# Filler matmuls on the tensor engine between the end of routing and the first expert group

A Trainium2 kernel in raw Bass, reviewed for correctness before it was run.

## The reference

~~~python
import numpy as np
import jax
import jax.numpy as jnp
def _softmax(x, axis=-1):
    return jax.nn.softmax(x, axis=axis)
def _gelu(x):
    return jax.nn.gelu(x, approximate=True)
def _silu(x):
    return jax.nn.silu(x)
def _sigmoid(x):
    return jax.nn.sigmoid(x)
def _layernorm(x, axis=-1, eps=1e-05):
    m = jnp.mean(x, axis=axis, keepdims=True)
    v = jnp.var(x, axis=axis, keepdims=True)
    return (x - m) / jnp.sqrt(v + eps)
def _scatter_add(tgt, idx, src, axis=0):
    return tgt.at[idx].add(src)
def _segment_sum(src, seg, n):
    return jax.ops.segment_sum(src, seg, n)
kernel_name = 'mk_prb_d1_jaxref_r8_c2b5ee'
def setup_inputs(seed: int=0):
    np.random.seed(seed)
    _w = jnp.asarray
    def _L0_attn_setup():
        import jax, jax.numpy as jnp
        import numpy as np
        D_MODEL = 128
        NUM_HEADS = 16
        DEPTH = D_MODEL // NUM_HEADS
        EPS_LN = 0.001
        EPS_QK = 1e-06
        def _split_heads(t):
            B, L, _ = t.shape
            return t.reshape(B, L, NUM_HEADS, DEPTH).transpose(0, 2, 1, 3)
        def _forward(x, Wq, bq, Wk, bk, Wv, bv, Wq2, bq2, Wk2, bk2, Wv2, bv2, Wo, bo, gamma, beta):
            B, L, _ = x.shape
            q = x @ Wq + bq
            k = x @ Wk + bk
            v = x @ Wv + bv
            q = _split_heads(q @ Wq2 + bq2)
            k = _split_heads(k @ Wk2 + bk2)
            v = _split_heads(v @ Wv2 + bv2)
            q = jax.nn.elu(q) + 1.0
            k = jax.nn.elu(k) + 1.0
            S = jnp.einsum('bhld,bhle->bhde', k, q)
            out = jnp.einsum('bhmd,bhde->bhme', v, S)
            qks = jnp.einsum('bhld,bhld->bhl', q, k) + EPS_QK
            out = out / qks[..., None]
            out = out.transpose(0, 2, 1, 3).reshape(B, L, D_MODEL)
            out = out @ Wo + bo
            y = x + out
            mu = jnp.mean(y, axis=-1, keepdims=True)
            var = jnp.var(y, axis=-1, keepdims=True)
            return gamma * (y - mu) * jax.lax.rsqrt(var + EPS_LN) + beta
        key = jax.random.key(seed)
        ks = jax.random.split(key, 16)
        s = 1.0 / np.sqrt(D_MODEL)
        def W(k):
            return jax.random.normal(k, (D_MODEL, D_MODEL), jnp.float32) * s
        def b(k):
            return jnp.zeros((D_MODEL,), jnp.float32)
        return {'x': jax.random.normal(ks[0], (4, 512, D_MODEL), jnp.float32), 'Wq': W(ks[1]), 'bq': b(ks[1]), 'Wk': W(ks[2]), 'bk': b(ks[2]), 'Wv': W(ks[3]), 'bv': b(ks[3]), 'Wq2': W(ks[4]), 'bq2': b(ks[4]), 'Wk2': W(ks[5]), 'bk2': b(ks[5]), 'Wv2': W(ks[6]), 'bv2': b(ks[6]), 'Wo': W(ks[7]), 'bo': b(ks[7]), 'gamma': jnp.ones((D_MODEL,), jnp.float32), 'beta': jnp.zeros((D_MODEL,), jnp.float32)}
    _L0_attn_in = _L0_attn_setup()
    def _L0_ffn_setup():
        import jax, jax.numpy as jnp
        import numpy as np
        TOPK = 8
        NUM_EXPERTS = 64
        FFN = 384
        CAPACITY = 160
        def _swiglu(x, w1, w2):
            h = x @ w1.T
            x1, x2 = jnp.split(h, 2, axis=-1)
            return x1 * jax.nn.silu(x2) @ w2.T
        key = jax.random.key(seed)
        ks = jax.random.split(key, 6)
        B, S, H = (1, 64, 128)
        scale = 0.02
        return {'hidden_states': jax.random.normal(ks[0], (B, S, H), jnp.float32), 'wg': jax.random.normal(ks[1], (NUM_EXPERTS, H), jnp.float32) * scale, 'shared_w1': jax.random.normal(ks[2], (2 * FFN, H), jnp.float32) * scale, 'shared_w2': jax.random.normal(ks[3], (H, FFN), jnp.float32) * scale, 'expert_w1': jax.random.normal(ks[4], (NUM_EXPERTS, 2 * FFN, H), jnp.float32) * scale, 'expert_w2': jax.random.normal(ks[5], (NUM_EXPERTS, H, FFN), jnp.float32) * scale}
    _L0_ffn_in = _L0_ffn_setup()
    _d = {'L0_attn_x': _L0_attn_in['x'], 'L0_attn_Wq': _L0_attn_in['Wq'], 'L0_attn_bq': _L0_attn_in['bq'], 'L0_attn_Wk': _L0_attn_in['Wk'], 'L0_attn_bk': _L0_attn_in['bk'], 'L0_attn_Wv': _L0_attn_in['Wv'], 'L0_attn_bv': _L0_attn_in['bv'], 'L0_attn_Wq2': _L0_attn_in['Wq2'], 'L0_attn_bq2': _L0_attn_in['bq2'], 'L0_attn_Wk2': _L0_attn_in['Wk2'], 'L0_attn_bk2': _L0_attn_in['bk2'], 'L0_attn_Wv2': _L0_attn_in['Wv2'], 'L0_attn_bv2': _L0_attn_in['bv2'], 'L0_attn_Wo': _L0_attn_in['Wo'], 'L0_attn_bo': _L0_attn_in['bo'], 'L0_attn_gamma': _L0_attn_in['gamma'], 'L0_attn_beta': _L0_attn_in['beta'], 'L0_ffn_wg': _L0_ffn_in['wg'], 'L0_ffn_shared_w1': _L0_ffn_in['shared_w1'], 'L0_ffn_shared_w2': _L0_ffn_in['shared_w2'], 'L0_ffn_expert_w1': _L0_ffn_in['expert_w1'], 'L0_ffn_expert_w2': _L0_ffn_in['expert_w2']}
    _x0 = _d['L0_attn_x']
    _d['L0_attn_x'] = jax.random.normal(jax.random.fold_in(jax.random.key(seed), 1), (16, 256, 128), dtype=_x0.dtype)
    del _x0
    return _d
def reference(L0_attn_x, L0_attn_Wq, L0_attn_bq, L0_attn_Wk, L0_attn_bk, L0_attn_Wv, L0_attn_bv, L0_attn_Wq2, L0_attn_bq2, L0_attn_Wk2, L0_attn_bk2, L0_attn_Wv2, L0_attn_bv2, L0_attn_Wo, L0_attn_bo, L0_attn_gamma, L0_attn_beta, L0_ffn_wg, L0_ffn_shared_w1, L0_ffn_shared_w2, L0_ffn_expert_w1, L0_ffn_expert_w2):
    def _L0_attn_ref(x, Wq, bq, Wk, bk, Wv, bv, Wq2, bq2, Wk2, bk2, Wv2, bv2, Wo, bo, gamma, beta):
        import jax, jax.numpy as jnp
        import numpy as np
        D_MODEL = 128
        NUM_HEADS = 16
        DEPTH = D_MODEL // NUM_HEADS
        EPS_LN = 0.001
        EPS_QK = 1e-06
        def _split_heads(t):
            B, L, _ = t.shape
            return t.reshape(B, L, NUM_HEADS, DEPTH).transpose(0, 2, 1, 3)
        def _forward(x, Wq, bq, Wk, bk, Wv, bv, Wq2, bq2, Wk2, bk2, Wv2, bv2, Wo, bo, gamma, beta):
            B, L, _ = x.shape
            q = x @ Wq + bq
            k = x @ Wk + bk
            v = x @ Wv + bv
            q = _split_heads(q @ Wq2 + bq2)
            k = _split_heads(k @ Wk2 + bk2)
            v = _split_heads(v @ Wv2 + bv2)
            q = jax.nn.elu(q) + 1.0
            k = jax.nn.elu(k) + 1.0
            S = jnp.einsum('bhld,bhle->bhde', k, q)
            out = jnp.einsum('bhmd,bhde->bhme', v, S)
            qks = jnp.einsum('bhld,bhld->bhl', q, k) + EPS_QK
            out = out / qks[..., None]
            out = out.transpose(0, 2, 1, 3).reshape(B, L, D_MODEL)
            out = out @ Wo + bo
            y = x + out
            mu = jnp.mean(y, axis=-1, keepdims=True)
            var = jnp.var(y, axis=-1, keepdims=True)
            return gamma * (y - mu) * jax.lax.rsqrt(var + EPS_LN) + beta
        return _forward(x, Wq, bq, Wk, bk, Wv, bv, Wq2, bq2, Wk2, bk2, Wv2, bv2, Wo, bo, gamma, beta)
    def _L0_ffn_ref(hidden_states, wg, shared_w1, shared_w2, expert_w1, expert_w2):
        import jax, jax.numpy as jnp
        import numpy as np
        TOPK = 8
        NUM_EXPERTS = 64
        FFN = 384
        CAPACITY = 160
        def _swiglu(x, w1, w2):
            h = x @ w1.T
            x1, x2 = jnp.split(h, 2, axis=-1)
            return x1 * jax.nn.silu(x2) @ w2.T
        B, S, H = hidden_states.shape
        T = B * S
        x = hidden_states.reshape(T, H)
        shared_out = _swiglu(x, shared_w1, shared_w2)
        logits = x.astype(jnp.float32) @ wg.T
        gates = jax.nn.softmax(logits, axis=-1)
        w_topk, idx_topk = jax.lax.top_k(gates, TOPK)
        denom = jnp.maximum(w_topk.sum(-1, keepdims=True), jnp.finfo(jnp.float32).eps)
        w_topk = w_topk / denom
        A = T * TOPK
        flat_e = idx_topk.reshape(A)
        flat_w = w_topk.reshape(A)
        flat_t = jnp.repeat(jnp.arange(T), TOPK)
        order = jnp.argsort(flat_e)
        se, st, sw = (flat_e[order], flat_t[order], flat_w[order])
        counts = jnp.zeros(NUM_EXPERTS, jnp.int32).at[flat_e].add(1)
        starts = jnp.cumsum(counts) - counts
        rank = jnp.arange(A) - starts[se]
        valid = rank < CAPACITY
        buf = jnp.zeros((NUM_EXPERTS, CAPACITY, H), x.dtype).at[se, rank].set(x[st], mode='drop')
        h = jnp.einsum('ech,efh->ecf', buf, expert_w1)
        x1, x2 = jnp.split(h, 2, axis=-1)
        out = jnp.einsum('ecf,ehf->ech', x1 * jax.nn.silu(x2), expert_w2)
        y = out[se, jnp.clip(rank, 0, CAPACITY - 1)]
        y = jnp.where(valid[:, None], y * sw[:, None].astype(y.dtype), 0.0)
        combined = jnp.zeros((T, H), x.dtype).at[st].add(y)
        return (shared_out + combined).reshape(B, S, H)
    x = L0_attn_x
    xn = _layernorm(x, axis=-1)
    x = x + _L0_attn_ref(xn, L0_attn_Wq, L0_attn_bq, L0_attn_Wk, L0_attn_bk, L0_attn_Wv, L0_attn_bv, L0_attn_Wq2, L0_attn_bq2, L0_attn_Wk2, L0_attn_bk2, L0_attn_Wv2, L0_attn_bv2, L0_attn_Wo, L0_attn_bo, L0_attn_gamma, L0_attn_beta) + _L0_ffn_ref(xn, L0_ffn_wg, L0_ffn_shared_w1, L0_ffn_shared_w2, L0_ffn_expert_w1, L0_ffn_expert_w2)
    return x
_drawn_inputs = setup_inputs
def setup_inputs(seed=0):
    import zlib
    import numpy as np
    out = dict(_drawn_inputs(seed))
    spreads = {'L0_attn_bq': (0.0, 0.8),
     'L0_attn_bk': (0.0, 0.752),
     'L0_attn_bv': (0.0, 0.57),
     'L0_attn_bq2': (0.0, 0.8),
     'L0_attn_bk2': (0.0, 0.8),
     'L0_attn_bv2': (0.0, 0.421),
     'L0_attn_bo': (0.0, 2.0),
     'L0_attn_gamma': (1.0, 0.2),
     'L0_attn_beta': (0.0, 0.655)}
    factors = {'L0_ffn_wg': 8.0,
     'L0_ffn_shared_w1': 8.0,
     'L0_ffn_shared_w2': 8.0,
     'L0_ffn_expert_w1': 8.0,
     'L0_ffn_expert_w2': 8.0}
    for name, (base, spread) in spreads.items():
        noise = np.random.default_rng([zlib.crc32(name.encode()), seed]).standard_normal(out[name].shape)
        drawn = base * np.exp(spread * noise) if base else spread * noise
        out[name] = jnp.asarray(drawn.astype(out[name].dtype))
    for name, factor in factors.items():
        out[name] = (out[name] * factor).astype(out[name].dtype)
    return out
~~~

## The kernel before

This version passed the check below.

Parts that the change does not touch are left out, as marked.

~~~python
import concourse.bass as bass
from concourse import mybir
from contextlib import ExitStack
def at_least(engine, semaphore, count):
    if count > 0:
        engine.wait_ge(semaphore, count)
def block_kernel(nc, x, weights_d, vectors_d, shared_w, expert_w, const_d, out):
    fp32, fp16, bf16, i32 = mybir.dt.float32, mybir.dt.float16, mybir.dt.bfloat16, mybir.dt.int32
    ALU, ACT, AX = mybir.AluOpType, mybir.ActivationFunctionType, mybir.AxisListType
    P = 128
    B, L, D = x.shape
    T = B * L
    NT = T // P
    TB = L // P
    E = expert_w.shape[0]
    M = 4
    NG = E // M
    CAP, TOPK = 160, 8
    REST = CAP - P
    FC = expert_w.shape[2] // P // 3
    ROW = D + E
    H, DH = 16, D // 16
    EPS_LN, EPS_ATT, EPS_QK = 1e-5, 1e-3, 1e-6
    LOW = -3.0e38
    BEHIND = 22
    RB = 4
    NR = NT // RB
    HALF = NT // 2
    WARM = 18
    ROUTED, LATE = 4, 8
    EARLY = NT - NG - LATE
# ... lines 32 to 67 left out
    BY_PE = (4, 5)
    finals = (0, 1, 2, 3, 6, 7, 4, 5)
    QUAD = 4
    ctx = ExitStack()
    with ctx:
        def sb(name, shape, dt=fp32):
            return ctx.enter_context(nc.sbuf_tensor(name, shape, dt))
        def sem(name):
            return ctx.enter_context(nc.semaphore(name))
        def dram(name, shape, dt=fp32):
            return nc.dram_tensor(name, shape, dt, kind="Internal").ap()
# ... lines 79 to 95 left out
        slot = sb("slot", [P, CAP], fp16)
        ones, half = sb("ones", [P, P]), sb("half", [P, 8])
        zeros, betas = sb("zeros", [P, 1024]), sb("betas", [P, 1024])
        wpack = sb("wpack", [P, weights_d.shape[1]])
# ... lines 100 to 141 left out
        with ExitStack() as routing:
            diag = routing.enter_context(nc.sbuf_tensor("diag", [P, NT * (P + 1)], bf16))
            step = routing.enter_context(nc.sbuf_tensor("step", [P, NT, M, NT], bf16))
# ... lines 145 to 157 left out
        bank = [ctx.enter_context(nc.psum_tensor(f"bank{i}", [P, 512], fp32)) for i in range(8)]
        Y, X, A, AQ, AV = bank[3:8]
# ... lines 160 to 209 left out
        def h_view(n, which, width):
            return bank[(2 * n + 2 - which) % 3][:, 0:FC * width].rearrange("p (c n) -> p c n", c=FC)
        N_ACC = -(-((T + P) * D // P) // 1024)
        NA = NT // M
# ... lines 214 to 443 left out
        def _(act):
# ... lines 445 to 514 left out
            def values_copy(a):
                act.wait_ge(v_full, v_at['values', a] + 1)
                if a > 0:
                    act.wait_ge(q_full, q_at['out', a - 1] + 1)
                act.activation(vT[:, :], AV[:, 0:L], ACT.Identity, bias=bvc[:, 0:1]).then_inc(v_done, 1)
            def out_copy(a):
                act.wait_ge(v_full, v_at['out T', a] + 1)
                if a > 0:
                    act.wait_ge(q_full, q_at['project', a - 1] + 1)
                act.activation(oT_s[:, :], AV[:, 0:L], ACT.Copy).then_inc(v_done, 1)
            def attention_std(k):
                end = min(QUAD * (k + 1), B - 1)
# ... lines 527 to 565 left out
            act.wait_ge(within_full, 1)
            act.activation(cum0[:, :], bank[1][:, 0:P], ACT.Copy).then_inc(cum0_done, 1)
            cum_copy(NR - 1)
            silu(('s', 4))
# ... lines 570 to 622 left out
        def _(dve):
            dve.memset(ones[:, :], 1.0).then_inc(ones_set, 1)
            def statistics(r):
                dve.wait_ge(x_in[r], 16)
# ... lines 627 to 681 left out
            def own_counts():
                dve.wait_ge(v_full, v_at['first counts',] + 1)
                dve.tensor_tensor(own[:, :, :], AV[:, 0:2 * E].rearrange("p (k m) -> p k m", m=M),
                                  block4[:, :].unsqueeze(1).to_broadcast([P, 2 * NG, M]), ALU.mult).then_inc(v_done, 1)
                dve.wait_ge(v_done, v_at['first counts',] + 1)
# ... lines 687 to 755 left out
            def rest_repeat(g):
# ... lines 757 to 760 left out
                dve.wait_ge(v_ready, g + 1)
                dve.tensor_scalar(vrep[:, :], ones[:, :], v_rest[:, g:g + 1], None, ALU.mult).then_inc(vrep_ready, 1)
            def rest_same(g):
                dve.wait_ge(a_full, a_at['same', g] + 1)
# ... lines 765 to 776 left out
            def queries_keys(a):
# ... lines 778 to 782 left out
                at_least(dve, eu_ready, a)
                src, done = (bank[2], qk0_done) if a == 0 else (AQ, q_done)
                dve.tensor_tensor(u1[:, :, :], src[:, :].rearrange("p (j n) -> p j n", j=TB),
                                  bqk1[:, :].unsqueeze(1).to_broadcast([P, TB, 2 * D]), ALU.add).then_inc(done, 1)
# ... lines 787 to 803 left out
            def heads(a):
                dve.wait_ge(v_full, v_at['kq', a] + 1)
                if a > 0:
                    dve.wait_ge(q_full, q_at['out', a - 1] + 1)
                dve.tensor_tensor(S_s[:, :].rearrange("p (i d) -> p i d", i=M), AV[:, 0:32].unsqueeze(1).to_broadcast([P, M, 32]),
                                  head.rearrange("p (i d) -> p i d", i=M), ALU.mult).then_inc(v_done, 1)
            def attention_scale(a):
# ... lines 811 to 997 left out
            add_first(6)
            shared_add(29)
            shared_mul(30)
            add_second(0)
            add_second(1)
            shared_add(30)
            shared_mul(31)
            add_second(2)
            add_second(3)
            shared_add(31)
            add_first(7)
            add_second(6)
            add_second(7)
            add_sums(0)
            add_sums(1)
        @block.tensor
        def _(pe):
            def rows_up(r):
                wait_normalised(pe, RB * (r + 1))
                at_least(pe, x_done, x_at['rows', r])
                for j in range(RB):
                    last = pe.transpose(X[:, j * P:(j + 1) * P], xn[:, RB * r + j, :], ident)
                last.then_inc(x_full, 1)
            def logits(r):
                pe.wait_ge(x_done, x_at['rows', r] + 1)
                if r == 0:
                    pe.wait_ge(s_wg, 16)
                at_least(pe, q_done, q_at['logits', r])
                for j in range(RB):
                    t = RB * r + j
                    last = pe.matmul(AQ[:, j * E:(j + 1) * E], xT[:, t * P:(t + 1) * P], wg_s[:, :], start=True, stop=True)
                last.then_inc(q_full, 1)
            def counts(r):
                pe.wait_ge(mask_ready, r + 1)
                if r == 0:
                    pe.wait_ge(cast_done, 1)
                at_least(pe, a_done, a_at['counts', r])
                for j in range(RB):
                    last = pe.matmul(A[0:E, j * P:(j + 1) * P], mask[:, RB * r + j + 1, :], upper[:, :], start=True, stop=True)
                last.then_inc(a_full, 1)
            def first_counts(r):
                pe.wait_ge(diag_ready, max(r - ROUTED + 2, 1))
                if r == 0:
                    pe.wait_ge(step_set, NT + 1)
                for n in range(RB * r, RB * r + RB):
                    first, end = n == 0, n == NT - 1
                    counted = pe.matmul(AV[:, 0:2 * E], step[:, n, :, :].rearrange("p m j -> p (m j)"),
                                        mask[:, n:n + 2, :].rearrange("p n e -> p (n e)"), start=first, stop=end)
                    within = pe.matmul(bank[1][:, 0:P], diag[:, P * n:P * n + P], upper[:, :], start=first, stop=end)
                if r == NR - 1:
                    counted.then_inc(v_full, 1)
                    within.then_inc(within_full, 1)
            def fold_weights():
                pe.wait_ge(y_done, down_at['fold',])
                pe.matmul(Y[:, 0:D], wqT_s, w2_s[:, 0, :], start=True, stop=True)
                pe.matmul(Y[:, D:2 * D], wkT_s, w2_s[:, 1, :], start=True, stop=True)
                pe.matmul(Y[:, 2 * D:3 * D], wvT_s, w2_s[:, 2, :], start=True, stop=True).then_inc(y_full, 1)
            def fold_bias():
                pe.wait_ge(brep_done, 2)
                pe.wait_ge(y_done, down_at['fold bias',])
                for k in range(2):
                    pe.matmul(Y[:, k * D:(k + 1) * D], brep[:, k, :], w2_s[:, k, :], start=True, stop=True)
                pe.matmul(Y[:, 2 * D:2 * D + 1], w2_s[:, 2, :], bcol[:, 2:3], start=True, stop=True).then_inc(y_full, 1)
            def shared_up(s):
                n = up_at['s', s]
                pe.wait_ge(x_done, x_at['rows', s // RB] + 1)
                for half_ in (1, 0):
                    if half_ == 1:
                        at_least(pe, ac_done, n - 1)
                    else:
                        at_least(pe, si_done, n)
                    for c in range(FC):
                        k = half_ * FC + c
                        last = pe.matmul(h_view(n, half_ + 1, P)[:, c, :], shw[:, k * P:(k + 1) * P], xT[:, s * P:(s + 1) * P],
                                         start=True, stop=True)
                    last.then_inc(h2_full if half_ else h1_full, 1)
            def shared_down(s):
                pe.wait_ge(ac_done, up_at['s', s] + 1)
                at_least(pe, y_done, down_at['s', s])
                for c in range(FC):
                    last = pe.matmul(Y[:, 0:P], acs[:, s % 2, c, :], shw[:, (2 * FC + c) * P:(2 * FC + c + 1) * P],
                                     start=(c == 0), stop=(c == FC - 1))
                last.then_inc(y_full, 1)
            def table(q):
                pe.wait_ge(a_done, a_at['table', q])
                if q == 0:
                    pe.wait_ge(cum0_done, 1)
                pe.wait_ge(hot_step, 3 * q + 4)
                if q == 0:
                    for m in range(M):
                        last = pe.matmul(A[:, m * P:(m + 1) * P], ohm[:, m, :], cum0[:, :], start=True, stop=True)
                else:
                    pe.wait_ge(cumB_in[q % 3], 16 * (M + 1) * (q // 3 + (q % 3 > 0)))
                    last = pe.matmul(A[:, :], oh[:, 0:P], cumB[:, q % 3, :, :].rearrange("p m t -> p (m t)"), start=True, stop=True)
                last.then_inc(a_full, 1)
                if q == 0:
                    pe.wait_ge(jb_done, 3)
                pe.wait_ge(x_done, x_at['table', q])
                pe.matmul(X[:, P:P + 8], oh[:, 0:P], jb[:, q, 0:M, :].rearrange("p m a -> p (m a)"), start=True, stop=True)
                rows_ = ohr[:, :, :].rearrange("p m r -> p (m r)")
                within = cum0[:, :] if q == 0 else cumL[:, q % 3, :]
                pe.matmul(X[:, 0:P], rows_, within, start=True, stop=True)
                pe.matmul(X[:, P + 8:P + 10], rows_, jb[:, q, M, :], start=True, stop=True).then_inc(x_full, 1)
            def first_rows(g):
                p = g % 2
                pe.wait_ge(x_done, x_at['first', g])
                for k, m in enumerate((M, 0, 1) if g > 0 else (M, 0)):
                    pe.wait_ge(g_in[p][m], 16 * (g // 2) + 16)
                    last = pe.transpose(X[:, k * P:(k + 1) * P], gath[:, p, m, 0:D], ident)
                last.then_inc(x_full, 1)
            def second_rows():
                pe.wait_ge(x_done, x_at['second', 0])
                pe.wait_ge(g_in[0][1], 16)
                pe.transpose(X[:, 2 * P:3 * P], gath[:, 0, 1, 0:D], ident).then_inc(x_full, 1)
            def pair_rows(g):
                p = g % 2
                pe.wait_ge(x_done, x_at['pair', g])
                for k, m in enumerate((2, 3)):
                    pe.wait_ge(g_in[p][m], 16 * (g // 2) + 16)
                    last = pe.transpose(X[:, k * P:(k + 1) * P], gath[:, p, m, 0:D], ident)
                last.then_inc(x_full, 1)
            def up(g, m):
                p, n = g % 2, up_at['e', g, m]
                rows = ('second', 0) if (g, m) == (0, 1) else ('first', g) if m < 2 else ('pair', g)
                pe.wait_ge(x_done, x_at[rows] + 1)
                if m < 2:
                    pe.wait_ge(xr_done, g + 1)
                pe.wait_ge(w_in[p][m], 16 * (g // 2) + 16)
                for half_ in (1, 0):
                    if half_ == 1:
                        pe.wait_ge(ac_done, n - 1)
                    else:
                        pe.wait_ge(si_done, n)
                    for c in range(FC):
                        k = half_ * FC + c
                        last = pe.matmul(h_view(n, half_ + 1, CAP)[:, c, :], ew[p][m][:, k * P:(k + 1) * P], xe[:, p, m, :],
                                         start=True, stop=True)
                    last.then_inc(h2_full if half_ else h1_full, 1)
            def down(g, m):
                pe.wait_ge(ac_done, up_at['e', g, m] + 1)
                pe.wait_ge(y_done, down_at['e', g, m])
                pe.wait_ge(wd_in[g % 2][m], 16 * (g // 2) + 16)
                for c in range(FC):
                    last = pe.matmul(Y[:, 0:P], ac[:, g % 2, m, c, 0:P], ew[g % 2][m][:, (6 + c) * P:(7 + c) * P],
                                     start=(c == 0), stop=(c == FC - 1))
                last.then_inc(y_full, 1)
            def down_rest(g):
                pe.wait_ge(a_done, a_at['rest', g])
                for c in range(FC):
                    for m in range(M):
                        last = pe.matmul(A[32 * m:32 * m + 32, 0:P], ac[:, g % 2, m, c, P:CAP], ew[g % 2][m][:, (6 + c) * P:(7 + c) * P],
                                         start=(c == 0), stop=(c == FC - 1))
                last.then_inc(a_full, 1)
            def rest_sum(g):
                pe.wait_ge(a_done, a_at['sum', g])
                pe.matmul(A[:, 0:P], eq[:, g % 2, :], ys[:, M, :], start=True, stop=True).then_inc(a_full, 1)
            def rest_turn(g):
                pe.wait_ge(vrep_ready, g + 1)
                pe.wait_ge(a_done, a_at['same', g])
                pe.transpose(A[:, 0:P], vrep[:, :], ident).then_inc(a_full, 1)
            def queries_keys(a):
                if a == 0:
                    pe.wait_ge(y_done, down_at['fold',] + 1)
                    pe.wait_ge(ac_done, ROUTED)
                else:
                    pe.wait_ge(q_done, q_at['qk', a])
                out_, full = (bank[2], qk0_full) if a == 0 else (AQ, q_full)
                for j in range(TB):
                    t = TB * a + j
                    last = pe.matmul(out_[:, j * 2 * D:(j + 1) * 2 * D], xT[:, t * P:(t + 1) * P], wqkv[:, 0:2 * D], start=True, stop=True)
                last.then_inc(full, 1)
            def values(a):
                pe.wait_ge(v_done, v_at['values', a])
                pe.matmul(AV[:, 0:L], wqkv[:, 2 * D:3 * D], xT[:, a * L:(a + 1) * L], start=True, stop=True).then_inc(v_full, 1)
            def keys_queries(a):
                pe.wait_ge(f_ready, a + 1)
                pe.wait_ge(v_done, v_at['kq', a])
                for j in range(TB):
                    for i in range(M):
                        last = pe.matmul(AV[32 * i:32 * i + 32, 0:32], f[:, j, D + 32 * i:D + 32 * i + 32], f[:, j, 32 * i:32 * i + 32],
                                         start=(j == 0), stop=(j == TB - 1))
                last.then_inc(v_full, 1)
            def attention_out(a):
                pe.wait_ge(v_done, v_at['kq', a] + 1)
                pe.wait_ge(q_done, q_at['out', a])
                for j in range(TB):
                    last = pe.matmul(AQ[:, j * D:(j + 1) * D], vT[:, j * P:(j + 1) * P], S_s[:, :], start=True, stop=True)
                last.then_inc(q_full, 1)
            def out_T(a):
                pe.wait_ge(q_done, q_at['out', a] + 1)
                pe.wait_ge(v_done, v_at['out T', a])
                for j in range(TB):
                    last = pe.transpose(AV[:, j * P:(j + 1) * P], o_s[:, j, :], ident)
                last.then_inc(v_full, 1)
            def out_projection(a):
                pe.wait_ge(v_done, v_at['out T', a] + 1)
                pe.wait_ge(q_done, q_at['project', a])
                for j in range(TB):
                    last = pe.matmul(AQ[:, j * D:(j + 1) * D], oT_s[:, j * P:(j + 1) * P], wo_s, start=True, stop=True)
                last.then_inc(q_full, 1)
            pe.wait_ge(ones_set, 1)
            for k in range(WARM):
                pe.matmul(bank[2][:, 0:P], ones[:, :], ones[:, :], start=True, stop=True)
            pe.wait_ge(s_ident, 16)
            rows_up(0)
            for r in range(NR):
                logits(r)
                if r == 0:
                    pe.wait_ge(s_shw, 16)
                if r < ROUTED:
                    shared_up(r)
                if r > 0:
                    counts(r - 1)
                if r + 1 < NR:
                    rows_up(r + 1)
                if r < ROUTED:
                    shared_down(r)
                if r == 4:
                    pe.wait_ge(s_w, 16)
                    fold_weights()
                    first_counts(0)
                if r == 5:
                    fold_bias()
                    first_counts(1)
                    first_counts(2)
                if r == 6:
                    queries_keys(0)
                    first_counts(3)
                    first_counts(4)
                if r == 7:
                    first_counts(5)
                    first_counts(6)
            first_counts(NR - 1)
            counts(NR - 1)
            pe.wait_ge(qk0_done, 1)
            values(0)
            shared_up(4)
            table(0)
            shared_up(5)
            shared_down(4)
            shared_up(6)
            keys_queries(0)
            shared_up(7)
            shared_down(5)
            attention_out(0)
            shared_down(6)
            out_T(0)
            first_rows(0)
            out_projection(0)
            for g in range(NG):
                a = g + 1
                up(g, 0)
                if g == 0:
                    second_rows()
                    shared_down(7)
                    table(1)
                if g > 0:
                    down(g - 1, 3)
                if a < B:
                    queries_keys(a)
                up(g, 1)
                pair_rows(g)
                if g > 0:
                    down_rest(g - 1)
                if a < B:
                    values(a)
                down(g, 0)
                up(g, 2)
                if g > 0:
                    rest_sum(g - 1)
                down(g, 1)
                if a < B:
                    keys_queries(a)
                rest_turn(g)
                if g < NG - 1:
                    shared_up(EARLY + g)
                    attention_out(a)
                if g + 2 < NG:
                    table(g + 2)
                up(g, 3)
                if a < B:
                    out_T(a)
                down(g, 2)
                if g + 1 < NG:
                    first_rows(g + 1)
                    out_projection(a)
                    shared_down(EARLY + g)
            shared_up(EARLY + NG - 1)
            down(NG - 1, 3)
            down_rest(NG - 1)
            shared_down(EARLY + NG - 1)
            rest_sum(NG - 1)
            shared_up(NT - LATE)
            for s in range(NT - LATE + 1, NT):
                shared_up(s)
                shared_down(s - 1)
            shared_down(NT - 1)
            pe.wait_ge(x_done, x_at['pair', NG - 1] + 1)
            pe.wait_ge(a_done, a_at['sum', NG - 1] + 1)
            for i in range(2):
                for k, r in enumerate(BY_PE):
                    pe.wait_ge(acc_in[i][RB * r // NA], 16)
                    last = pe.matmul((X, A)[k][:, :], ident, acc_back(i, r).rearrange("p n d -> p (n d)"), start=(i == 0), stop=(i == 1))
                    if i == 1:
                        last.then_inc(sums_full, 1)
def kernel(**inputs):
    import numpy as _np
    import concourse.bacc as _bacc
    from concourse import mybir as _mybir
    from concourse.bass_utils import run_bass_kernel_spmd as _run
    a = {n: _np.asarray(v) for n, v in inputs.items()}
    P, M = 128, 4
    x = a['L0_attn_x']
    B, L, D = x.shape
    NT = B * L // P
    def packed(w1, w2):
        up = _np.swapaxes(w1, -1, -2)
        down = _np.swapaxes(w2, -1, -2)
        c = down.shape[-2] // P
        down = down.reshape(down.shape[:-2] + (c, P, D))
        down = _np.swapaxes(down, -3, -2).reshape(down.shape[:-3] + (P, c * D))
        return _np.concatenate([up, down], axis=-1)
    def layer(n):
        return a['L0_attn_' + n]
    arrays = {'x': x}
    arrays['weights'] = _np.concatenate(
        [layer('Wq').T, layer('Wk').T, layer('Wv').T, layer('Wq2'), layer('Wk2'), layer('Wv2'), layer('Wo'),
         a['L0_ffn_wg'].T] + [layer(n)[:, None] for n in ('bq', 'bk', 'bv', 'bv2')], axis=1)
    arrays['vectors'] = _np.concatenate([layer(n) for n in ('bq2', 'bk2', 'bo', 'gamma', 'beta')])
    arrays['shared_w'] = packed(a['L0_ffn_shared_w1'], a['L0_ffn_shared_w2'])
    arrays['expert_w'] = packed(a['L0_ffn_expert_w1'], a['L0_ffn_expert_w2'])
    p = _np.arange(P)
    row, col = p[:, None], p[None, :]
    rest = P + p % 32
    cols = _np.stack([p, p, p, p, rest, B * L + p, B * L + p + P, -_np.ones(P)], axis=1)
    block4 = (row // 32 == _np.arange(M)[None, :])
    jrow = _np.concatenate([block4 * (row % 32 + 1), row % 32 + 1], axis=1)
    constants = [
        row == col,
        row <= col,
        (row // 32 == col // 32) & (row < col),
        col < row,
        row // 8 == col // 8,
        _np.broadcast_to(_np.arange(160)[None, :], (P, 160)),
        cols, block4, jrow]
    arrays['constants'] = _np.concatenate(constants, axis=1).astype(_np.float32)
    nc = _bacc.Bacc("TRN2", target_bir_lowering=False, num_devices=1)
    given, args = {}, []
    for n, v in arrays.items():
        v = _np.ascontiguousarray(v)
        given[f"in_{n}"] = v
        args.append(nc.dram_tensor(f"in_{n}", v.shape, _mybir.dt.from_np(v.dtype), kind="ExternalInput").ap())
    args.append(nc.dram_tensor("out_0", (B * L + P, D), _mybir.dt.float32, kind="ExternalOutput").ap())
    block_kernel(nc, *args)
    r = _run(nc, [given], core_ids=[0])
    return r.results[0]["out_0"][:B * L].reshape(B, L, D)
~~~

## The change

The change adds a helper, `keep_busy`, that issues dummy 128×128 matmuls of `ones` by `ones` into the last quarter of a PSUM bank. Sixteen of them go where the tensor engine would wait on other engines, from the end of the routing loop to the first expert group. They keep the array active so that its clock stays at full rate. `bank[2]` takes the filler while `AV` and `bank[1]` hold open count accumulations, and `AV`'s columns 384 to 511 take it afterwards.

~~~diff
--- before.py
+++ after.py
@@ -1194,8 +1194,11 @@
                 pe.wait_ge(q_done, q_at['project', a])
                 for j in range(TB):
                     last = pe.matmul(AQ[:, j * D:(j + 1) * D], oT_s[:, j * P:(j + 1) * P], wo_s, start=True, stop=True)
                 last.then_inc(q_full, 1)
+            def keep_busy(k, where):
+                for _ in range(k):
+                    pe.matmul(where[:, 3 * P:4 * P], ones[:, :], ones[:, :], start=True, stop=True)
             pe.wait_ge(ones_set, 1)
             for k in range(WARM):
                 pe.matmul(bank[2][:, 0:P], ones[:, :], ones[:, :], start=True, stop=True)
             pe.wait_ge(s_ident, 16)
@@ -1226,25 +1229,31 @@
                     first_counts(4)
                 if r == 7:
                     first_counts(5)
                     first_counts(6)
+            keep_busy(6, bank[2])
             first_counts(NR - 1)
             counts(NR - 1)
             pe.wait_ge(qk0_done, 1)
             values(0)
             shared_up(4)
+            keep_busy(5, AV)
             table(0)
             shared_up(5)
             shared_down(4)
             shared_up(6)
+            keep_busy(1, AV)
             keys_queries(0)
             shared_up(7)
             shared_down(5)
+            keep_busy(1, AV)
             attention_out(0)
             shared_down(6)
             out_T(0)
             first_rows(0)
+            keep_busy(2, AV)
             out_projection(0)
+            keep_busy(1, AV)
             for g in range(NG):
                 a = g + 1
                 up(g, 0)
                 if g == 0:
~~~

## The check

The check is the build for the chip, then a run in the instruction-level simulator with its race detector on. The run must end, and the outputs must be finite and agree with the reference within bounds. The ways it can end:

A. it passes
B. a data race: two accesses to the same memory (SBUF, PSUM or DRAM) that nothing orders, a PSUM bank conflict among them
C. a semaphore race: a wait that different increments can meet, or an increment or clear that is not ordered with a wait and can change what the wait sees
D. deadlock or hang: instructions wait on each other for ever, whether the build finds the cycle, the simulator stops, or the run times out
E. NaN or inf turns up in an output or on the way
F. wrong values: finite, but they differ from the reference by more than the check allows
G. a read of memory that was never written or still holds another tile's data, or an access out of bounds
H. the build refuses the kernel: no space, an operand or instruction that the hardware rules do not allow, or a check of the builder such as low-precision accumulation
I. the chip stops the program with an error

## The review, before the run

**`bank[2]`, the six fillers after the routing loop (highest risk).** At `r == 6` the PE runs `queries_keys(0)`, which selects `bank[2]` for `a == 0`. TB = 256/128 = 2, so `out_[:, j * 2 * D:(j + 1) * 2 * D]` covers columns 0–255 and 256–511, the whole bank. The filler writes `where[:, 3 * P:4 * P]`, columns 384–511. Those are the keys of the second token tile of batch 0.

The reader is the vector engine: `src[:, :].rearrange(...)` with `src = bank[2]`, a read of all 512 columns that increments `qk0_done`. The PE's guard is `pe.wait_ge(qk0_done, 1)`. It stands after `counts(NR - 1)`, and the filler stands before `first_counts(NR - 1)`, so the filler is issued ahead of the guard.

Another wait could order the pair only if it implies that the vector read has ended. Between `queries_keys(0)` and the filler the PE waits for these:
- `first_counts(3)` to `first_counts(6)`: `diag_ready` up to 6−4+2 = 4
- `logits(7)`: row copies, and `q_done` for the previous logits
- `counts(6)`: `mask_ready` ≥ 7 and `a_done`

All of these concern routing rounds up to 6, or the copies for round 7. They would cover the read only if the vector engine did its query/key add before finishing round 6, and that call order is not shown. The old position of the guard, after the wait for mask 8 and just before `shared_up(4)`, suggests a later read. `shared_up(4)` is the next user: with n = 4, `h_view(n, 2)` is bank (8+2−2)%3 = 2.

If the filler wins, those keys become 128.0 before the bias is added. PE program order does not protect a read by another engine.

**`AV`, the other ten fillers.** Columns 384–511 are otherwise unused: values and `out_T` take 0–255, counts 0–127, keys/queries 0–31. No bytes overlap. The bank is shared, however, and the Trainium skill's PSUM page says that two engines in one bank and quadrant collide even at disjoint columns.
- `keep_busy(5, AV)` follows `values(0)` and `shared_up(4)`. `values_copy(0)` reads `AV[:, 0:L]` on the scalar engine, and no wait on its `v_done` comes in between.
- The filler before `keys_queries(0)` precedes that function's own `v_done` wait. Later `si_done` waits may order it indirectly.
- The filler before `attention_out(0)` precedes `pe.wait_ge(v_done, v_at['kq', a] + 1)`, while `heads(0)` may be reading `AV[:, 0:32]`.
- The two before `out_projection(0)` precede the wait for `out_copy(0)`.
- The last one follows `out_projection(0)`, whose wait covers `out_copy(0)`. It is safe.

The shown PE code otherwise hands PSUM banks between engines under waits. The fillers bypass that.

**Accumulation flags.** `start=True` clears the written bits of the whole bank on the 32-partition quadrants it writes, for a filler all four. When the six `bank[2]` fillers run, the open groups are in `AV` and `bank[1]`, so they survive. The `AV` fillers run after `first_counts(7)` has closed its group and never inside the loops of `keys_queries`. Safe.

**Semaphores.** The fillers neither increment nor wait, so no count shifts and no new cycle arises. `values(0)`, `keys_queries(0)` and `out_T(0)` see the same `v_full` totals. Safe.

**Operands and shapes.** `ones` is [128,128] fp32, is set before `ones_set`, and already feeds the warm-up. The output is 128 fp32 columns inside one 512-column bank. No uninitialised read, out-of-bounds access or NaN source arises.

**Least trust:** `keep_busy(6, bank[2])`, a real byte overlap with pending keys, issued before the existing `qk0_done` wait. The `AV` fillers are a second, independent exposure through bank sharing.

Chances: A 13%, B 79%, C 1%, D 1%, E 1%, F 3%, G 1%, H 1%, I 0%.
Forecast: B.

## The result

The version failed with a data race.

~~~text
PsumBankConflict: PSUM bank conflict (core 0): PE WRITE(bank2) and the earlier DVE READ(bank2) both use PSUM bank 2, partitions 0-31, and nothing orders them: the earlier instruction is DVE instruction #163 and engine PE is only synchronized with DVE instructions through #162. Two engines may not access one 2048-byte PSUM bank within the same 32-partition quadrant at the same time, reads included and whether or not their bytes overlap (here partitions 0-127 on DVE and 0-127 on PE): the bank is one single-ported RAM per partition and the hardware does not arbitrate. On trn2 the NEFF runs to completion and NRT reports TRAINIUM_NC_ERROR_TYPE_PSUM_COLLISION (NRT_EXEC_COMPLETED_WITH_ERR, code 1004), a colliding read can return corrupted data and a colliding Activation or DVE write is mostly dropped; measured for every pairing of a PE write, an Activation read or write and a DVE read or write in one block, clean across quadrants and across banks. Order the two with a semaphore wait, or put them on different banks. (neuron-cc's scheduler fences such pairs, in a pass concourse does not run; Tile serializes the accesses to each PSUM bank.)
Prior Instruction I-2535 : DVE TensorTensor wait:S[fold_done]>=1 out=[dt.float32@u1_set:[[512, 128], [1, 512]]] in=[dt.float32@bank2_set:[[512, 128], [1, 512]], dt.float32@bqk1_set:[[256, 128], [0, 2], [1, 256]]] op=AluOpType.add  update:S[first_qk_done]++1
Current Instruction I-4845 :  PE Matmult out=[dt.float32@bank2_set+384:[[512, 128], [1, 128]]] in=[dt.float32@ones_set:[[128, 128], [1, 128]], dt.float32@ones_set:[[128, 128], [1, 128]]] start_tensor_calc=True stop_tensor_calc=True tile_size=(128, 128) tile_position=(0, 0) 
~~~

## The repair

A later version passed the same check. Against the failing version:

~~~diff
--- before.py
+++ after.py
@@ -1224,41 +1224,43 @@
                     first_counts(1)
                     first_counts(2)
                 if r == 6:
                     queries_keys(0)
                     first_counts(3)
                     first_counts(4)
                 if r == 7:
                     first_counts(5)
                     first_counts(6)
-            keep_busy(6, bank[2])
+            keep_busy(6, bank[0])
             first_counts(NR - 1)
             counts(NR - 1)
             pe.wait_ge(qk0_done, 1)
             values(0)
             shared_up(4)
-            keep_busy(5, AV)
+            pe.wait_ge(cum0_done, 1)
+            keep_busy(5, bank[1])
             table(0)
             shared_up(5)
             shared_down(4)
             shared_up(6)
-            keep_busy(1, AV)
+            pe.wait_ge(a_done, a_at['table', 0] + 1)
+            keep_busy(1, A)
             keys_queries(0)
             shared_up(7)
             shared_down(5)
-            keep_busy(1, AV)
+            keep_busy(1, A)
             attention_out(0)
             shared_down(6)
             out_T(0)
             first_rows(0)
-            keep_busy(2, AV)
+            keep_busy(2, A)
             out_projection(0)
-            keep_busy(1, AV)
+            keep_busy(1, A)
             for g in range(NG):
                 a = g + 1
                 up(g, 0)
                 if g == 0:
                     second_rows()
                     shared_down(7)
                     table(1)
                 if g > 0:
                     down(g - 1, 3)
~~~

## Which parts matter

Each of these was run through the same check:

- the repair without its part at lines 1244 to 1244 (from `keep_busy(1, AV)`) of the failing version: passed the check
- only the part of the repair at lines 1233 to 1233 (from `keep_busy(6, bank[2])`) of the failing version: failed with a data race ("PsumBankConflict: PSUM bank conflict (core 0): Activation READ(bank7) and the earlier PE WRITE(bank7) both use PSUM bank 7, partitions 0-31, and nothing orders them: the earlier instruction is PE instruction #240 and engine Activation is only synchronized with PE instructions through #232. Two engines may not access one 2048-byte PSUM bank within the same 32-partition quadrant at the same time, reads included and whether or not their bytes overlap (here partitions 0-127 on PE and 0-127 on Activation): the bank is one single-ported RAM per partition and t")
- the repair without its part at lines 1239 to 1239 (from `keep_busy(5, AV)`) of the failing version: failed with a data race ("PsumBankConflict: PSUM bank conflict (core 0): Activation READ(bank7) and the earlier PE WRITE(bank7) both use PSUM bank 7, partitions 0-31, and nothing orders them: the earlier instruction is PE instruction #240 and engine Activation is only synchronized with PE instructions through #232. Two engines may not access one 2048-byte PSUM bank within the same 32-partition quadrant at the same time, reads included and whether or not their bytes overlap (here partitions 0-127 on PE and 0-127 on Activation): the bank is one single-ported RAM per partition and t")
- the repair without its part at lines 1253 to 1255 (from `keep_busy(2, AV)`) of the failing version: failed with a data race ("PsumBankConflict: PSUM bank conflict (core 0): Activation READ(bank7) and the earlier PE WRITE(bank7) both use PSUM bank 7, partitions 0-31, and nothing orders them: the earlier instruction is PE instruction #292 and engine Activation is only synchronized with PE instructions through #288. Two engines may not access one 2048-byte PSUM bank within the same 32-partition quadrant at the same time, reads included and whether or not their bytes overlap (here partitions 0-127 on PE and 0-127 on Activation): the bank is one single-ported RAM per partition and t")
- only the part of the repair at lines 1239 to 1239 (from `keep_busy(5, AV)`) of the failing version: failed with a data race, as before
- only the part of the repair at lines 1244 to 1244 (from `keep_busy(1, AV)`) of the failing version: failed with a data race, as before

## Why

**The fault.** `keep_busy(6, bank[2])` writes a bank whose result the vector engine may not have finished reading, since nothing orders the two.

At `r == 6` the tensor engine runs `queries_keys(0)`, which picks `bank[2]` for `a == 0`. With TB = 2 and D = 128 the two matmuls fill columns 0–255 and 256–511, the whole bank. The vector engine reads it back in one `tensor_tensor` add into `u1`, over all 512 columns, and that add increments `qk0_done`. In tensor-engine order come `first_counts(3)` and `first_counts(4)`, the `r == 7` work, the six fillers into columns 384–511, `first_counts(NR - 1)`, `counts(NR - 1)`, and only then `pe.wait_ge(qk0_done, 1)`. The guard stands after the write it would have to protect. In the version that passed, the tensor engine did not touch `bank[2]` between `queries_keys(0)` and that wait.

The message says the same. The earlier access is DVE instruction #163, reading `bank2` and updating `first_qk_done`. The later one is a matmul of `ones` into `bank2_set+384`. The tensor engine "is only synchronized with DVE instructions through #162", one short of the read. In this run the read came first, but nothing in the kernel made it so.

**More faults behind the first.** With only the 1233 part of the repair, the checker got past bank 2 and stopped on bank 7, which is `AV` by `bank[3:8]`. The repair without its 1239 part stops with the same text, so `keep_busy(5, AV)` is a second race. The reader must be a scalar-engine read of `AV`. By code order it is `values_copy(0)`, which waits only on the `v_full` increment from `values(0)`, before the fillers.

The repair without its 1253–1255 part fails on bank 7 again. The likely pair is `keep_busy(2, AV)` against `out_copy(0)`, because those fillers stand after `out_T(0)` and before the `v_done` wait in `out_projection(0)`.

**What the repair does.**
- `keep_busy(6, bank[0])` removes the reported conflict. `queries_keys(0)` waits for `ac_done` ≥ ROUTED, so the first four shared tiles have left their banks. The next writer of `bank[0]` is `shared_up(4)` (n = 4, `half_` = 0: (8+2−1)%3 = 0), on the tensor engine itself. This is a cure.
- `pe.wait_ge(cum0_done, 1)` with `keep_busy(5, bank[1])` orders the fillers after the scalar engine's `cum0` copy. `table(0)` needed that wait anyway.
- The three fillers of the last two calls move to `A`, which no printed tensor-engine code but the fillers writes between `table(0)` and `table(1)`; the added `a_done` wait covers the reader of `table(0)`'s result in `A`. This removes the `out_copy(0)` conflict.

**What is not needed.** The part at 1244, the `a_done` wait and the move of one filler to `A`, can be left out and the check still passes. In that run the later `A` fillers lack the explicit `a_done` wait too, so some other wait must already have ordered them after the reader of `table(0)`'s result; the printed code does not settle which. At that point the `AV` write was already ordered after `values_copy(0)`, perhaps through the `si_done` waits of `shared_up`; the scalar engine's order is partly left out.

**Not settled.** The filler before `attention_out(0)` was moved too, but no run keeps only that one on `AV`. The final `keep_busy(1, AV)` shares its part with the pair before it. Code order puts it after the wait for `out_copy(0)`, so it looks harmless (not run). Moving `keep_busy(6, bank[2])` below `pe.wait_ge(qk0_done, 1)` should also clear the first message (not run).

## On a chip

Yes, it can do harm: the Trainium skill's PSUM page reports that a tensor-engine write meeting a vector or scalar read in one bank and quadrant raises `PSUM_COLLISION` (status 1004) and that colliding reads mostly return wrong data, even at disjoint columns, which covers the `AV` fillers too. By the code, a `bank[2]` filler that ran before the read would also replace the second token tile's keys with 128.0. Whether the accesses coincide in time on a chip is not shown.

## The review in hindsight

The review named the exact line, the exact reader and the missing order, and chose the right letter. The deciding step was placing the guard in code order: "It stands after `counts(NR - 1)`, and the filler stands before `first_counts(NR - 1)`, so the filler is issued ahead of the guard." It then listed every other wait in between and asked whether one could imply that the read had ended, leaving open only the vector engine's call order, which is not printed. The tool's "through #162" against #163 confirms that none did.

The second exposure was also right. Runs confirm a conflict for `keep_busy(5, AV)` and for the part that holds `keep_busy(2, AV)`. The filler before `keys_queries(0)` was listed with the hedge that `si_done` waits "may order it indirectly", and the run that left that part unrepaired passed. The suspicion about the filler before `attention_out(0)` remains unconfirmed, since no run isolates it. No real flaw changed the forecast.

## What to carry to other kernels

When filler or warm-up writes are added to a finished schedule, find for each one the last access to that PSUM bank by each other engine, reads and writes alike, and check that a wait on its completion stands before the new write in program order. Check also that the bank holds no open accumulation group and no data that a later read needs. Unused columns are no protection: the conflict is per bank and 32-partition quadrant, as the runs on `AV` show. After the first conflict is cleared, the checker may reveal another, so examine every site of the helper separately.
